# A change to a kernel

A Trainium2 kernel in raw Bass. Each change is traced through the code before it is run; then its result is given, and at the end why.

## The inputs

The reference program's inputs, by name, type and shape:

~~~text
x: float32 [32, 256, 256]
cond_1024: float32 [32, 256]
L0_cond_router_w: float32 [8, 256]
L0_cond_router_t_w: float32 [8, 256]
L0_cond_router_bias: float32 [8]
L0_cond_sw1: float32 [512, 256]
L0_cond_sw3: float32 [512, 256]
L0_cond_sw2: float32 [256, 512]
L0_cond_rw1: float32 [8, 128, 256]
L0_cond_rw2: float32 [8, 256, 128]
L1_cond_Wx: float32 [256, 256]
L1_cond_Wh: float32 [256, 256]
L1_cond_b: float32 [256]
~~~

## The kernel

This version passes the check below.

~~~python
from contextlib import ExitStack
import concourse.bass as bass
from concourse import mybir
F32 = mybir.dt.float32
F32R = mybir.dt.float32r
BF16 = mybir.dt.bfloat16
F16 = mybir.dt.float16
ALU = mybir.AluOpType
ACT = mybir.ActivationFunctionType
AX = mybir.AxisListType
P = 128
BATCH, TIME, DIM = 32, 256, 256
EXPERTS = 8
HIDDEN_SHARED = 512
STEPS = 16
TOK = STEPS * BATCH
CHUNKS = TIME // STEPS
KT = DIM // P
SHARED = HIDDEN_SHARED // P
BLOCKS = SHARED + EXPERTS
TILES = 2 * SHARED + EXPERTS
LAG = 4
EPS = 1e-9
H_SCALE = 2.0 ** 12
W_SCALE = 2.0 ** 13
PRODUCTS = [[0, 1], [0]]
EXPONENT = 0x7F800000
BIAS_ROWS = 96
RING = [0, 1, 2] * 5 + [1]
W1, W3, W2, R1, R2, WX = 0, 1024, 2048, 3072, 5120, 7168
W_COLS = 7680
GROUP = 1024
GROUPS = [(a, min(a + GROUP, W_COLS)) for a in range(0, W_COLS, GROUP)]
WH, COND, RW, RT, RB, RANK = 0, 512, 576, 592, 608, 616
S_COLS = 624
DOWN = {0: [(10, (0, 1), 1)], 1: [(11, (0, 1), 1)],
        4: [(0, (0,), 0)], 5: [(0, (1,), 0)], 6: [(1, (0,), 0)], 7: [(1, (1,), 0)],
        8: [(2, (0, 1), 0)], 9: [(3, (0, 1), 0)],
        **{10 + e: [(4 + e, (0, 1), 0)] for e in range(6)}}
ROUTER_OPS = 27
SCALE_OPS, WH_OPS, B_OPS = 5, 5, 11
LOGIT_OPS = 3
def moe_rnn(nc, x_in, w_in, s_in, b_in, scratch, out):
    with ExitStack() as ctx:
        def sb(name, shape, dt=F32):
            return ctx.enter_context(nc.sbuf_tensor(name, shape, dt))
        def pb(name, shape):
            return ctx.enter_context(nc.psum_tensor(name, shape, F32))
        def sem(name):
            return ctx.enter_context(nc.semaphore(name))
        w_raw = sb("w_raw", [P, W_COLS - 4 * GROUP])
        w_hi = sb("w_hi", [P, W_COLS], F32R)
        w_lo = sb("w_lo", [P, W_COLS], F32R)
        small = sb("small", [P, S_COLS])
        x = [sb(f"x{p}", [P, KT, TOK]) for p in range(2)]
        x_hi = [sb(f"x_hi{p}", [P, KT, TOK], F32R) for p in range(2)]
        x_lo = [sb(f"x_lo{p}", [P, KT, TOK], F32R) for p in range(2)]
        x1 = [sb(f"x1_{p}", [P, KT, TOK]) for p in range(2)]
        x1_hi = sb("x1_hi", [P, KT, TOK], F32R)
        x1_lo = sb("x1_lo", [P, KT, TOK], F32R)
        h = [sb(f"h{p}", [P, KT, TOK]) for p in range(2)]
        h_part = [[sb(f"h_part{n}_{s}", [P, KT, BATCH], F16) for s in range(2)] for n in range(2)]
        wh_part = [sb(f"wh_part{n}", [P, KT * DIM], F16) for n in range(2)]
        row_max = sb("row_max", [P, 1])
        wh_max = sb("wh_max", [P, 1])
        wh_inv = sb("wh_inv", [P, 1])
        x_factor = sb("x_factor", [P, 1])
        tanh_scale = sb("tanh_scale", [P, 1])
        wh_rest = sb("wh_rest", [P, KT * DIM])
        b_raw = sb("b_raw", [BIAS_ROWS, DIM])
        b_part = [sb(f"b_part{n}", [BIAS_ROWS, DIM], BF16) for n in range(3)]
        b_rows = sb("b_rows", [BIAS_ROWS, DIM], BF16)
        ones = sb("ones", [BIAS_ROWS, TOK], BF16)
        gate_bc = [sb(f"gate_bc{p}", [P, EXPERTS, TOK]) for p in range(2)]
        g = [sb(f"g{i}", [P, TOK]) for i in range(2)]
        u = sb("u", [P, TOK])
        hs = [sb(f"hs{i}", [P, TOK]) for i in range(2)]
        hs_hi = [sb(f"hs_hi{i}", [P, TOK], F32R) for i in range(3)]
        hs_lo = [sb(f"hs_lo{i}", [P, TOK], F32R) for i in range(3)]
        rw_pad = sb("rw_pad", [P, KT, P], F32R)
        t_bias = sb("t_bias", [BATCH, EXPERTS])
        route_t = sb("route_t", [BATCH, STEPS, 32])
        logit = sb("logit", [BATCH, STEPS, EXPERTS])
        score = sb("score", [BATCH, STEPS, EXPERTS])
        sel = sb("sel", [BATCH, STEPS, EXPERTS])
        hit = sb("hit", [BATCH, STEPS, EXPERTS])
        first = sb("first", [BATCH, STEPS, EXPERTS])
        second = sb("second", [BATCH, STEPS, EXPERTS])
        top = sb("top", [BATCH, STEPS])
        den = sb("den", [BATCH, STEPS])
        inv = sb("inv", [BATCH, STEPS])
        big = sb("big", [BATCH, STEPS])
        comb = sb("comb", [BATCH, STEPS, 32])
        comb_t = [sb(f"comb_t{p}", [32, TOK]) for p in range(2)]
        gelu_probe = sb("gelu_probe", [BATCH, 1])
        up = [pb(f"up{i}", [P, TOK]) for i in range(3)]
        acc = [pb(f"acc{m}", [P, TOK]) for m in range(KT)]
        rec = pb("rec", [P, KT, TOK])
        route = pb("route", [P, 512])
        small_loaded = sem("small_loaded")
        w_loaded = [sem(f"w_loaded{i}") for i in range(len(GROUPS))]
        x_loaded = [sem(f"x_loaded{p}") for p in range(2)]
        comb_stored = sem("comb_stored")
        gate_loaded = [sem(f"gate_loaded{p}") for p in range(2)]
        out_stored = [sem(f"out_stored{p}") for p in range(2)]
        w_hi_done = sem("w_hi_done")
        w_lo_done = sem("w_lo_done")
        w_rest_done = sem("w_rest_done")
        rw_cleared = sem("rw_cleared")
        rw_hi_done = sem("rw_hi_done")
        rw_lo_done = sem("rw_lo_done")
        comb_cleared = sem("comb_cleared")
        x_hi_done = sem("x_hi_done")
        x_lo_done = sem("x_lo_done")
        t_bias_done = sem("t_bias_done")
        t_bias_copied = sem("t_bias_copied")
        route_done = sem("route_done")
        score_done = sem("score_done")
        router_step = sem("router_step")
        up_done = sem("up_done")
        down_done = sem("down_done")
        act_done = sem("act_done")
        u_done = sem("u_done")
        hs_done = sem("hs_done")
        hi_done = sem("hi_done")
        lo_done = sem("lo_done")
        x1_done = sem("x1_done")
        x1_hi_done = sem("x1_hi_done")
        x1_lo_done = sem("x1_lo_done")
        wx_done = sem("wx_done")
        rec_done = sem("rec_done")
        h_done = sem("h_done")
        part_done = [sem(f"part{n}_done") for n in range(2)]
        b_loaded = sem("b_loaded")
        row_max_done = sem("row_max_done")
        wh_max_done = sem("wh_max_done")
        scale_step = sem("scale_step")
        wx_scaled = sem("wx_scaled")
        wh_step = sem("wh_step")
        b_step = sem("b_step")
        out_done = sem("out_done")
        block = ctx.enter_context(nc.Block())
        def schedule(eng, prologue, body):
            prologue()
            body(0, 0, new=True, one=False, two=False, nxt=True)
            body(1, 1, new=True, one=True, two=False, nxt=True)
            body(2, 0, new=True, one=True, two=True, nxt=True)
            with eng.Fori(1, CHUNKS // 2 - 1) as pair:
                body(pair * 2 + 1, 1, new=True, one=True, two=True, nxt=True)
                body(pair * 2 + 2, 0, new=True, one=True, two=True, nxt=True)
            body(CHUNKS - 1, 1, new=True, one=True, two=True, nxt=False)
            body(CHUNKS, 0, new=False, one=True, two=True, nxt=False)
            body(CHUNKS + 1, 1, new=False, one=False, two=True, nxt=False)
        def steps_of(c, i, one, two):
            if known(c, CHUNKS - 1):
                if i < LAG:
                    return [(2, STEPS - LAG + i)]
                if i < 8:
                    return [(1, i - LAG)]
                r = i - LAG + (i - 7) // 2
                return [(1, r)] if i % 2 else [(1, r), (1, r + 1)]
            if i < LAG:
                return [(2, STEPS - LAG + i)] if two and not known(c, CHUNKS) else []
            return [(1, i - LAG)] if one else []
        def raw(n):
            a, b = GROUPS[n]
            if R1 <= a < WX:
                return gate_bc[1][:, :, :].rearrange("p e n -> p (e n)")[:, a - R1:b - R1]
            return w_raw[:, a:b] if a < R1 else w_raw[:, a - 4 * GROUP:b - 4 * GROUP]
        def known(c, n):
            return isinstance(c, int) and c == n
        def below(c, n):
            return isinstance(c, int) and c < n
        def nth(c, par):
            return c * 8 + (16 - 8 * par)
        @block.sync
        def _(sp):
            def load_x(c, par):
                sp.dma_start(x[par][:, :, :], x_in[bass.ts(c, P), :].rearrange("p (k n) -> p k n", k=KT)
                             ).then_inc(x_loaded[par], 16)
            def load_w(n):
                a, b = GROUPS[n]
                sp.dma_start(raw(n), w_in[:, a:b]).then_inc(w_loaded[n], 16)
            def gates(c, par):
                sp.wait_ge(router_step, c * ROUTER_OPS + ROUTER_OPS)
                if not below(c, 2):
                    sp.wait_ge(gate_loaded[par], nth(c - 2, par))
                rows = scratch[par * EXPERTS:(par + 1) * EXPERTS, :]
                sp.dma_start(rows, comb_t[par][0:EXPERTS, :]).then_inc(comb_stored, 16)
                sp.wait_ge(comb_stored, c * 16 + 16)
                if not below(c, 2):
                    sp.wait_ge(hs_done, c * BLOCKS - BLOCKS)
                if known(c, 1):
                    sp.wait_ge(w_rest_done, 5)
                flat = rows.rearrange("(o e) n -> o (e n)", o=1)
                sp.dma_start(gate_bc[par][:, :, :].rearrange("p e n -> p (e n)"),
                             flat.broadcast_to([P, EXPERTS * TOK])).then_inc(gate_loaded[par], 16)
            def prologue():
                load_x(0, 0)
                load_w(0)
                load_w(1)
                load_x(1, 1)
                for n in range(2, len(GROUPS)):
                    load_w(n)
            def body(c, par, new, one, two, nxt):
                if known(c, 0):
                    gates(0, 0)
                if nxt and not known(c, 0):
                    sp.wait_ge(x1_done, c * KT)
                    load_x(c + 1, 1 - par)
                if two:
                    sp.wait_ge(out_done, c - 1)
                    sp.dma_start(out[bass.ts(c - 2, P), :].rearrange("p (k n) -> p k n", k=KT),
                                 x1[par][:, :, :]).then_inc(out_stored[par], 16)
                if nxt:
                    gates(c + 1, 1 - par)
            schedule(sp, prologue, body)
            for par in range(2):
                sp.wait_ge(out_stored[par], 16 * (CHUNKS // 2))
        @block.tensor
        def _(pe):
            def three(dst, col, hi, lo, start, stop, inc=None):
                wh, wl = w_hi[:, col:col + P], w_lo[:, col:col + P]
                pe.matmul(dst, wh, hi, start=start, stop=False, skip_group_check=True)
                pe.matmul(dst, wh, lo, start=False, stop=False, skip_group_check=True)
                mm = pe.matmul(dst, wl, hi, start=False, stop=stop, skip_group_check=True)
                if inc is not None:
                    mm.then_inc(inc, 1)
            def router(c, par):
                if known(c, 0):
                    pe.wait_ge(rw_lo_done, 1)
                    pe.wait_ge(t_bias_copied, 1)
                else:
                    pe.wait_ge(router_step, c * ROUTER_OPS + (1 - ROUTER_OPS))
                pe.wait_ge(x_lo_done, c + 1)
                for k in range(KT):
                    for part in (x_hi, x_lo):
                        mm = pe.matmul(route[:, :], rw_pad[:, k, :], part[par][:, k, :],
                                       start=(k == 0 and part is x_hi),
                                       stop=(k == KT - 1 and part is x_lo))
                mm.then_inc(route_done, 1)
            def recur(q, r):
                cols = slice(r * BATCH, (r + 1) * BATCH)
                if known(q, 0) and r == 0:
                    pe.wait_ge(wh_step, 1)
                    for m in range(KT):
                        for k in range(KT):
                            mm = pe.matmul(rec[:, m, cols],
                                           small[:, WH + k * DIM + m * P:WH + k * DIM + (m + 1) * P],
                                           small[:, COND + k * BATCH:COND + (k + 1) * BATCH],
                                           start=False, stop=(k == KT - 1), skip_group_check=True)
                    mm.then_inc(rec_done, 1)
                    return
                if known(q, 0) and r == 1:
                    pe.wait_ge(wh_step, WH_OPS)
                for n in range(2):
                    pe.wait_ge(part_done[n], q * STEPS + r)
                    for m in range(KT):
                        for k in range(KT):
                            for w in PRODUCTS[n]:
                                mm = pe.matmul(rec[:, m, cols],
                                               wh_part[w][:, k * DIM + m * P:k * DIM + (m + 1) * P],
                                               h_part[n][(r - 1) % 2][:, k, :], start=False,
                                               stop=(n == 1 and k == KT - 1 and w == PRODUCTS[1][-1]),
                                               skip_group_check=True)
                mm.then_inc(rec_done, 1)
            def input_part(q):
                if known(q, 0):
                    pe.wait_ge(b_step, B_OPS)
                else:
                    pe.wait_ge(h_done, q * STEPS)
                for m in range(KT):
                    pe.matmul(rec[:, m, :], b_rows[:, m * P:(m + 1) * P], ones[:, :],
                              start=True, stop=False, skip_group_check=True)
                for k in range(KT):
                    pe.wait_ge(x1_lo_done, q * KT + (k + 1))
                    for m in range(KT):
                        last = k == KT - 1 and m == KT - 1
                        three(rec[:, m, :], WX + k * DIM + m * P, x1_hi[:, k, :], x1_lo[:, k, :],
                              False, False, wx_done if last else None)
            def up_waits(c, i):
                back, prev = 0, i - 1
                while RING[prev % TILES] != RING[i]:
                    prev -= 1
                if prev < 0:
                    back, prev = 1, prev + TILES
                if not (known(c, 0) and back):
                    if prev >= 2 * SHARED:
                        pe.wait_ge(act_done, c * BLOCKS + (prev - SHARED + 1 - back * BLOCKS))
                    elif prev % 2:
                        pe.wait_ge(hs_done, c * BLOCKS + (prev // 2 + 1 - back * BLOCKS))
                    else:
                        pe.wait_ge(u_done, c * SHARED + (prev // 2 + 1 - back * SHARED))
                if i == 0:
                    pe.wait_ge(x_lo_done, c + 1)
                if known(c, 0):
                    if i < 2:
                        pe.wait_ge(w_lo_done, i + 1)
                    if i in (8, 12):
                        pe.wait_ge(w_rest_done, i // 4)
            def up_tile(c, i, par, ks):
                if ks[0] == 0:
                    up_waits(c, i)
                for k in ks:
                    if i < 2 * SHARED:
                        col = (W3 if i % 2 else W1) + k * HIDDEN_SHARED + (i // 2) * P
                    else:
                        col = R1 + (i - 2 * SHARED) * DIM + k * P
                    three(up[RING[i]][:, :], col, x_hi[par][:, k, :], x_lo[par][:, k, :],
                          k == 0, k == KT - 1, up_done if k == KT - 1 else None)
            def down(c, b, ms):
                if ms[0] == 0:
                    pe.wait_ge(lo_done, c * BLOCKS + (b + 1))
                    if b == 0 and not known(c, 0):
                        pe.wait_ge(x1_done, c * KT)
                    if known(c, 0) and b in (0, 4, 8):
                        pe.wait_ge(w_rest_done, {0: 1, 4: 4, 8: 5}[b])
                for m in ms:
                    col = (W2 + b * DIM if b < SHARED else R2 + (b - SHARED) * DIM) + m * P
                    three(acc[m][:, :], col, hs_hi[b % 3][:, :], hs_lo[b % 3][:, :],
                          b == 0, b == BLOCKS - 1, down_done if m == KT - 1 else None)
            def prologue():
                pe.wait_ge(small_loaded, 16)
                for k in range(KT):
                    mm = pe.matmul(route[0:BATCH, 0:EXPERTS],
                                   small[:, COND + k * BATCH:COND + (k + 1) * BATCH],
                                   small[:, RT + k * EXPERTS:RT + (k + 1) * EXPERTS],
                                   start=(k == 0), stop=(k == KT - 1))
                mm.then_inc(t_bias_done, 1)
                router(0, 0)
            def body(c, par, new, one, two, nxt):
                for i in range(STEPS):
                    steps = steps_of(c, i, one, two)
                    for back, r in steps[:1]:
                        recur(c - back, r)
                    if new and i == 3:
                        up_tile(c, 3, par, (1,))
                    elif new:
                        up_tile(c, i, par, (0, 1))
                    if new and i == 2:
                        up_tile(c, 3, par, (0,))
                    for back, r in steps[1:]:
                        recur(c - back, r)
                    if i == LAG + 2 and nxt:
                        router(c + 1, 1 - par)
                    for b, ms, back in DOWN.get(i, []):
                        if back and one:
                            down(c - 1, b, ms)
                        if not back and new:
                            down(c, b, ms)
                    if i == LAG - 1 and one:
                        if known(c, 1):
                            pe.wait_ge(w_rest_done, 6)
                        input_part(c - 1)
            schedule(pe, prologue, body)
        @block.scalar
        def _(act):
            def split_w(n):
                a, b = GROUPS[n]
                act.wait_ge(w_loaded[n], 16)
                if n == len(GROUPS) - 1:
                    act.wait_ge(wx_scaled, 1)
                act.copy(w_hi[:, a:b], raw(n)).then_inc(w_hi_done, 1)
            def split_x(c, par):
                act.wait_ge(x_loaded[par], nth(c, par))
                if not below(c, 2):
                    act.wait_ge(up_done, c * TILES - TILES)
                act.copy(x_hi[par][:, :, :], x[par][:, :, :]).then_inc(x_hi_done, 1)
            def squash(c, b):
                tile = 2 * b if b < SHARED else b + SHARED
                act.wait_ge(up_done, c * TILES + (tile + 1))
                if not (known(c, 0) and b < 2):
                    act.wait_ge(hs_done, c * BLOCKS + (b - 1))
                if b < SHARED:
                    ins = act.activation(g[b % 2][:, :], up[RING[tile]][:, :], ACT.Tanh, scale=0.5)
                else:
                    ins = act.activation(g[b % 2][:, :], up[RING[tile]][:, :], ACT.Gelu)
                ins.then_inc(act_done, 1)
            def high(c, b):
                act.wait_ge(hs_done, c * BLOCKS + (b + 1))
                if not (known(c, 0) and b < 3):
                    act.wait_ge(down_done, c * BLOCKS + (b - 2))
                act.copy(hs_hi[b % 3][:, :], hs[b % 2][:, :]).then_inc(hi_done, 1)
            def recur(q, r, par):
                if r == 0 and not below(q, 2):
                    act.wait_ge(out_done, q - 1)
                act.wait_ge(rec_done, q * STEPS + (r + 1))
                if known(q, 0) and r == 0:
                    act.wait_ge(scale_step, SCALE_OPS)
                cols = slice(r * BATCH, (r + 1) * BATCH)
                act.activation(h[par][:, :, cols], rec[:, :, cols], ACT.Tanh, scale=tanh_scale[:, :]
                               ).then_inc(h_done, 1)
            def sigmoid(c):
                act.wait_ge(router_step, c * ROUTER_OPS + LOGIT_OPS)
                act.activation(score[:, :, :], logit[:, :, :], ACT.Sigmoid).then_inc(score_done, 1)
            def load_gelu(c):
                act.wait_ge(score_done, c + 1)
                act.activation(gelu_probe[:, :], score[:, 0, 0:1], ACT.Gelu)
            def prologue():
                act.dma_start(small[:, :], s_in[:, :]).then_inc(small_loaded, 16)
                act.dma_start(b_raw[:, :], b_in.broadcast_to([BIAS_ROWS, DIM])).then_inc(b_loaded, 16)
                act.wait_ge(rw_cleared, 1)
                act.wait_ge(small_loaded, 16)
                act.copy(rw_pad[:, :, 0:EXPERTS],
                         small[:, RW:RW + KT * EXPERTS].rearrange("p (k e) -> p k e", k=KT)
                         ).then_inc(rw_hi_done, 1)
                split_x(0, 0)
                split_w(0)
                split_w(1)
                sigmoid(0)
            def body(c, par, new, one, two, nxt):
                for i in range(STEPS):
                    if i == 0 and one:
                        squash(c - 1, BLOCKS - 1)
                    if new and i in (1, 3, 5, 7):
                        squash(c, i // 2)
                    if new and i > 8:
                        squash(c, SHARED + i - 9)
                    steps = steps_of(c, i, one, two)
                    for back, r in steps[:1]:
                        recur(c - back, r, par if back == 2 else 1 - par)
                    if i == 0 and one:
                        high(c - 1, BLOCKS - 1)
                    if i == 2 and one:
                        for k in range(KT):
                            act.wait_ge(x1_done, c * KT - KT + (k + 1))
                            if not known(c, 1):
                                act.wait_ge(wx_done, c - 1)
                            act.copy(x1_hi[:, k, :], x1[1 - par][:, k, :]).then_inc(x1_hi_done, 1)
                    if new and i in (3, 4, 6, 8):
                        high(c, {3: 0, 4: 1, 6: 2, 8: 3}[i])
                    if new and i > 8:
                        high(c, SHARED + i - 9)
                    for back, r in steps[1:]:
                        recur(c - back, r, par if back == 2 else 1 - par)
                    if i == 4 and nxt:
                        split_x(c + 1, 1 - par)
                    if known(c, 0):
                        if i in (0, 2, 3, 5, 6, 14):
                            split_w({0: 2, 2: 3, 3: 4, 5: 5, 6: 6, 14: 7}[i])
                    if i == 7 and nxt:
                        sigmoid(c + 1)
                    if i == 8 and nxt:
                        load_gelu(c + 1)
            schedule(act, prologue, body)
        @block.gpsimd
        def _(pool):
            pool.memset(rw_pad[:, :, :].bitcast(F32), 0.0).then_inc(rw_cleared, 1)
            pool.memset(comb[:, :, :], 0.0).then_inc(comb_cleared, 1)
            pool.memset(b_rows[:, :], 0.0).then_inc(b_step, 1)
            pool.memset(ones[:, :], 1.0).then_inc(b_step, 1)
            def low_w(n):
                a, b = GROUPS[n]
                pool.wait_ge(w_hi_done, n + 1)
                pool.tensor_tensor(w_lo[:, a:b], raw(n), w_hi[:, a:b].bitcast(F32), ALU.subtract
                                   ).then_inc(w_rest_done, 1)
            low_w(2)
            pool.wait_ge(row_max_done, 1)
            nc.gpsimd.partition_all_reduce(wh_max[:, :], row_max[:, :], P, bass.bass_isa.ReduceOp.max
                                           ).then_inc(wh_max_done, 1)
            for n in range(3, len(GROUPS) - 1):
                low_w(n)
            pool.wait_ge(scale_step, SCALE_OPS)
            pool.wait_ge(w_loaded[-1], 16)
            pool.tensor_scalar(raw(len(GROUPS) - 1), raw(len(GROUPS) - 1), x_factor[:, :], None, ALU.mult
                               ).then_inc(wx_scaled, 1)
            wh = small[:, WH:WH + KT * DIM]
            pool.tensor_scalar(wh, wh, x_factor[:, :], None, ALU.mult).then_inc(wh_step, 1)
            pool.wait_ge(b_loaded, 16)
            pool.tensor_scalar(b_raw[:, :], b_raw[:, :], x_factor[0:BIAS_ROWS, :], None, ALU.mult
                               ).then_inc(b_step, 1)
            pool.wait_ge(wh_step, 1)
            pool.tensor_scalar(wh_rest[:, :], wh, 1.0 / H_SCALE, None, ALU.mult).then_inc(wh_step, 1)
            pool.wait_ge(wh_step, 2)
            pool.tensor_copy(wh_part[0][:, :], wh_rest[:, :]).then_inc(wh_step, 1)
            pool.wait_ge(wh_step, 3)
            pool.tensor_tensor(wh_rest[:, :], wh_rest[:, :], wh_part[0][:, :], ALU.subtract
                               ).then_inc(wh_step, 1)
            pool.wait_ge(wh_step, 4)
            pool.tensor_copy(wh_part[1][:, :], wh_rest[:, :]).then_inc(wh_step, 1)
            for n in range(3):
                pool.wait_ge(b_step, 3 + 2 * n)
                pool.tensor_copy(b_part[n][:, :], b_raw[:, :]).then_inc(b_step, 1)
                if n < 2:
                    pool.wait_ge(b_step, 4 + 2 * n)
                    pool.tensor_tensor(b_raw[:, :], b_raw[:, :], b_part[n][:, :], ALU.subtract
                                       ).then_inc(b_step, 1)
            pool.wait_ge(b_step, 8)
            for n in range(3):
                if n:
                    pool.wait_ge(b_step, 8 + n)
                pool.tensor_copy(b_rows[32 * n:32 * n + 1, :], b_part[n][32 * n:32 * n + 1, :]
                                 ).then_inc(b_step, 1)
            pool.wait_ge(b_step, B_OPS)
            low_w(len(GROUPS) - 1)
        @block.vector
        def _(dve):
            def low_w(n):
                a, b = GROUPS[n]
                dve.wait_ge(w_hi_done, n + 1)
                dve.tensor_tensor(w_lo[:, a:b], raw(n), w_hi[:, a:b].bitcast(F32), ALU.subtract
                                  ).then_inc(w_lo_done, 1)
            def low_x(c, par):
                dve.wait_ge(x_hi_done, c + 1)
                dve.tensor_tensor(x_lo[par][:, :, :], x[par][:, :, :], x_hi[par][:, :, :].bitcast(F32),
                                  ALU.subtract).then_inc(x_lo_done, 1)
            def half_silu(c, j):
                dve.wait_ge(act_done, c * BLOCKS + (j + 1))
                if j:
                    dve.wait_ge(hs_done, c * BLOCKS + j)
                dve.scalar_tensor_tensor(out=u[:, :], in0=g[j % 2][:, :], scalar=1.0,
                                         in1=up[RING[2 * j]][:, :], op0=ALU.add, op1=ALU.mult
                                         ).then_inc(u_done, 1)
            def shared_product(c, j):
                dve.wait_ge(u_done, c * SHARED + (j + 1))
                dve.wait_ge(up_done, c * TILES + (2 * j + 2))
                dve.scalar_tensor_tensor(out=hs[j % 2][:, :], in0=u[:, :], scalar=0.5,
                                         in1=up[RING[2 * j + 1]][:, :], op0=ALU.mult, op1=ALU.mult
                                         ).then_inc(hs_done, 1)
            def routed_product(c, e, par):
                b = SHARED + e
                if e == 0:
                    dve.wait_ge(gate_loaded[par], nth(c, par))
                dve.wait_ge(act_done, c * BLOCKS + (b + 1))
                dve.tensor_tensor(hs[b % 2][:, :], g[b % 2][:, :], gate_bc[par][:, e, :], ALU.mult
                                  ).then_inc(hs_done, 1)
            def low(c, b):
                dve.wait_ge(hi_done, c * BLOCKS + (b + 1))
                dve.tensor_tensor(hs_lo[b % 3][:, :], hs[b % 2][:, :], hs_hi[b % 3][:, :].bitcast(F32),
                                  ALU.subtract).then_inc(lo_done, 1)
            def each(a):
                return a.rearrange("p (t o) -> p t o", o=1).broadcast_to([BATCH, STEPS, EXPERTS])
            def per_expert(a):
                return a.rearrange("p (o e) -> p o e", o=1).broadcast_to([BATCH, STEPS, EXPERTS])
            def logits(c):
                base = c * ROUTER_OPS
                dve.wait_ge(route_done, c + 1)
                if known(c, 0):
                    dve.wait_ge(t_bias_copied, 1)
                dve.transpose(route_t[:, :, :].rearrange("p s r -> p (s r)"), route[0:32, :]
                              ).then_inc(router_step, 1)
                dve.wait_ge(router_step, base + 1)
                dve.tensor_tensor(logit[:, :, :], route_t[:, :, 0:EXPERTS],
                                  route_t[:, :, EXPERTS:2 * EXPERTS], ALU.add).then_inc(router_step, 1)
                dve.wait_ge(router_step, base + 2)
                dve.tensor_tensor(logit[:, :, :], logit[:, :, :], per_expert(t_bias[:, :]), ALU.add
                                  ).then_inc(router_step, 1)
            def selection(c):
                dve.wait_ge(score_done, c + 1)
                dve.tensor_tensor(sel[:, :, :], score[:, :, :],
                                  per_expert(small[0:BATCH, RB:RB + EXPERTS]), ALU.add
                                  ).then_inc(router_step, 1)
            def reach(c, n):
                base = c * ROUTER_OPS + n
                dve.wait_ge(router_step, base)
                dve.tensor_reduce(top[:, :], sel[:, :, :], AX.X, ALU.max).then_inc(router_step, 1)
                dve.wait_ge(router_step, base + 1)
                dve.tensor_tensor(hit[:, :, :], sel[:, :, :], each(top[:, :]), ALU.is_equal
                                  ).then_inc(router_step, 1)
                dve.wait_ge(router_step, base + 2)
                dve.tensor_tensor(hit[:, :, :], hit[:, :, :],
                                  per_expert(small[0:BATCH, RANK:RANK + EXPERTS]), ALU.mult
                                  ).then_inc(router_step, 1)
            def lowest(c, n, one):
                base = c * ROUTER_OPS + n
                dve.wait_ge(router_step, base)
                dve.tensor_reduce(top[:, :], hit[:, :, :], AX.X, ALU.max).then_inc(router_step, 1)
                dve.wait_ge(router_step, base + 1)
                dve.tensor_tensor(one[:, :, :], hit[:, :, :], each(top[:, :]), ALU.is_equal
                                  ).then_inc(router_step, 1)
            def strike_first(c):
                dve.wait_ge(router_step, c * ROUTER_OPS + 9)
                dve.scalar_tensor_tensor(out=sel[:, :, :], in0=first[:, :, :], scalar=-3.0e38,
                                         in1=sel[:, :, :], op0=ALU.mult, op1=ALU.add
                                         ).then_inc(router_step, 1)
            def picked_sum(c):
                base = c * ROUTER_OPS
                dve.wait_ge(router_step, base + 15)
                dve.tensor_tensor(second[:, :, :], first[:, :, :], second[:, :, :], ALU.add
                                  ).then_inc(router_step, 1)
                dve.wait_ge(router_step, base + 16)
                if known(c, 0):
                    dve.wait_ge(comb_cleared, 1)
                dve.tensor_tensor(comb[:, :, 0:EXPERTS], second[:, :, :], score[:, :, :], ALU.mult
                                  ).then_inc(router_step, 1)
                dve.wait_ge(router_step, base + 17)
                dve.tensor_reduce(den[:, :], comb[:, :, 0:EXPERTS], AX.X, ALU.add
                                  ).then_inc(router_step, 1)
                dve.wait_ge(router_step, base + 18)
                dve.tensor_scalar(inv[:, :], den[:, :], EPS, None, ALU.add).then_inc(router_step, 1)
                dve.tensor_scalar(big[:, :], den[:, :], EPS, None, ALU.is_gt).then_inc(router_step, 1)
            def factors(c):
                base = c * ROUTER_OPS
                dve.wait_ge(router_step, base + 19)
                dve.reciprocal(inv[:, :], inv[:, :]).then_inc(router_step, 1)
                dve.wait_ge(router_step, base + 21)
                dve.tensor_tensor(inv[:, :], inv[:, :], big[:, :], ALU.mult).then_inc(router_step, 1)
                dve.tensor_scalar(big[:, :], big[:, :], -0.5, 0.5, ALU.mult, ALU.add
                                  ).then_inc(router_step, 1)
            def combine(c, par):
                base = c * ROUTER_OPS
                dve.wait_ge(router_step, base + 23)
                dve.tensor_tensor(comb[:, :, 0:EXPERTS], comb[:, :, 0:EXPERTS], each(inv[:, :]), ALU.mult
                                  ).then_inc(router_step, 1)
                dve.tensor_tensor(second[:, :, :], second[:, :, :], each(big[:, :]), ALU.mult
                                  ).then_inc(router_step, 1)
                dve.wait_ge(router_step, base + 25)
                dve.tensor_tensor(comb[:, :, 0:EXPERTS], comb[:, :, 0:EXPERTS], second[:, :, :], ALU.add
                                  ).then_inc(router_step, 1)
                dve.wait_ge(router_step, base + 26)
                if not below(c, 2):
                    dve.wait_ge(comb_stored, c * 16 - 16)
                dve.transpose(comb_t[par][:, :], comb[:, :, :].rearrange("p t e -> p (t e)")
                              ).then_inc(router_step, 1)
            def routing(c, par, piece):
                if piece == 0:
                    selection(c)
                    reach(c, 4)
                if piece == 1:
                    lowest(c, 7, first)
                    strike_first(c)
                if piece == 2:
                    reach(c, 10)
                if piece == 3:
                    lowest(c, 13, second)
                if piece == 4:
                    picked_sum(c)
                if piece == 5:
                    factors(c)
                if piece == 6:
                    combine(c, par)
            def residual(c, par, m):
                if m == 0:
                    dve.wait_ge(down_done, c * BLOCKS + BLOCKS)
                    if not below(c, 2):
                        dve.wait_ge(out_stored[par], nth(c - 2, par))
                dve.scalar_tensor_tensor(out=x1[par][:, m, :], in0=acc[m][:, :], scalar=1.0 / 3.0,
                                         in1=x[par][:, m, :], op0=ALU.mult, op1=ALU.add
                                         ).then_inc(x1_done, 1)
            def low_x1(c, par, k):
                dve.wait_ge(x1_hi_done, c * KT + (k + 1))
                dve.tensor_tensor(x1_lo[:, k, :], x1[par][:, k, :], x1_hi[:, k, :].bitcast(F32),
                                  ALU.subtract).then_inc(x1_lo_done, 1)
            def output(c, par):
                dve.wait_ge(h_done, c * STEPS + STEPS)
                dve.tensor_tensor(x1[par][:, :, :], x1[par][:, :, :], h[par][:, :, :], ALU.add
                                  ).then_inc(out_done, 1)
            def split_h(q, r, par):
                if not (known(q, CHUNKS - 1) and r == STEPS - 1):
                    cols = slice(r * BATCH, (r + 1) * BATCH)
                    parts = [h_part[n][r % 2][:, :, :] for n in range(2)]
                    dve.wait_ge(h_done, q * STEPS + (r + 1))
                    dve.tensor_scalar(parts[0], h[par][:, :, cols], H_SCALE, None, ALU.mult
                                      ).then_inc(part_done[0], 1)
                    dve.wait_ge(part_done[0], q * STEPS + (r + 1))
                    dve.scalar_tensor_tensor(out=parts[1], in0=h[par][:, :, cols], scalar=H_SCALE,
                                             in1=parts[0], op0=ALU.mult, op1=ALU.subtract
                                             ).then_inc(part_done[1], 1)
            def factors_of_wh():
                i32 = mybir.dt.int32
                dve.wait_ge(wh_max_done, 1)
                dve.tensor_scalar(wh_max[:, :], wh_max[:, :], 2.0 ** -30, 2.0 ** 90, ALU.max, ALU.min
                                  ).then_inc(scale_step, 1)
                dve.wait_ge(scale_step, 1)
                dve.tensor_scalar(wh_max[:, :].bitcast(i32), wh_max[:, :].bitcast(i32), EXPONENT, None,
                                  ALU.bitwise_and).then_inc(scale_step, 1)
                dve.wait_ge(scale_step, 2)
                dve.tensor_scalar(wh_inv[:, :].bitcast(i32), wh_max[:, :].bitcast(i32), -1.0,
                                  float(254 << 23), ALU.mult, ALU.add).then_inc(scale_step, 1)
                dve.tensor_scalar(tanh_scale[:, :], wh_max[:, :], 1.0 / (H_SCALE * W_SCALE), None,
                                  ALU.mult).then_inc(scale_step, 1)
                dve.wait_ge(scale_step, 3)
                dve.tensor_scalar(x_factor[:, :], wh_inv[:, :], H_SCALE * W_SCALE, None, ALU.mult
                                  ).then_inc(scale_step, 1)
            def prologue():
                dve.wait_ge(t_bias_done, 1)
                dve.tensor_copy(t_bias[:, :], route[0:BATCH, 0:EXPERTS]).then_inc(t_bias_copied, 1)
                dve.wait_ge(rw_hi_done, 1)
                dve.tensor_tensor(rw_pad[:, :, EXPERTS:2 * EXPERTS],
                                  small[:, RW:RW + KT * EXPERTS].rearrange("p (k e) -> p k e", k=KT),
                                  rw_pad[:, :, 0:EXPERTS].bitcast(F32), ALU.subtract
                                  ).then_inc(rw_lo_done, 1)
                low_x(0, 0)
                low_w(0)
                logits(0)
                low_w(1)
                routing(0, 0, 0)
                dve.tensor_reduce(row_max[:, :], small[:, WH:WH + KT * DIM], AX.X, ALU.max,
                                  apply_absolute_value=True).then_inc(row_max_done, 1)
            def body(c, par, new, one, two, nxt):
                for i in range(STEPS):
                    steps = steps_of(c, i, one, two)
                    if i == 0 and one:
                        routed_product(c - 1, EXPERTS - 1, 1 - par)
                    if i == 2 and one:
                        residual(c - 1, 1 - par, 0)
                    if i > 8 and new:
                        routed_product(c, i - 9, par)
                    for back, r in steps[:1]:
                        split_h(c - back, r, par if back == 2 else 1 - par)
                    if i == 0 and one:
                        low(c - 1, BLOCKS - 1)
                    if i == 2 and one:
                        residual(c - 1, 1 - par, 1)
                        low_x1(c - 1, 1 - par, 0)
                        low_x1(c - 1, 1 - par, 1)
                    if i in (2, 4, 6, 8) and new:
                        shared_product(c, i // 2 - 1)
                    if i in (1, 3, 5, 7) and new:
                        half_silu(c, i // 2)
                    if i in (3, 4, 6, 8) and new:
                        low(c, {3: 0, 4: 1, 6: 2, 8: 3}[i])
                    if i > 8 and new:
                        low(c, SHARED + i - 9)
                    for back, r in steps[1:]:
                        split_h(c - back, r, par if back == 2 else 1 - par)
                    if i == 3 and two:
                        output(c - 2, par)
                    if i == 4 and nxt:
                        low_x(c + 1, 1 - par)
                    if known(c, 0):
                        for piece in {1: (1,), 2: (2, 3), 3: (4,), 4: (5, 6)}.get(i, ()):
                            routing(0, 0, piece)
                        if i == 8:
                            factors_of_wh()
                    if i == 6 and nxt:
                        logits(c + 1)
                    if i >= 8 and i < 15 and nxt:
                        routing(c + 1, 1 - par, i - 8)
            schedule(dve, prologue, body)
def kernel(x, cond_1024, L0_cond_router_w, L0_cond_router_t_w, L0_cond_router_bias, L0_cond_sw1,
           L0_cond_sw3, L0_cond_sw2, L0_cond_rw1, L0_cond_rw2, L1_cond_Wx, L1_cond_Wh, L1_cond_b):
    import numpy as np
    import concourse.bacc as bacc
    from concourse.bass_utils import run_bass_kernel_spmd
    def rows(a):
        a = np.asarray(a).reshape(KT, P, -1)
        return a.transpose(1, 0, 2).reshape(P, -1)
    def cols(a):
        return rows(np.asarray(a).T)
    x_np = np.asarray(x).reshape(BATCH, CHUNKS, STEPS, KT, P).transpose(1, 4, 3, 2, 0)
    x_np = np.ascontiguousarray(x_np).reshape(CHUNKS * P, KT * TOK)
    sw2, rw1, rw2 = np.asarray(L0_cond_sw2), np.asarray(L0_cond_rw1), np.asarray(L0_cond_rw2)
    w_np = np.concatenate([
        cols(L0_cond_sw1), cols(L0_cond_sw3),
        sw2.T.reshape(SHARED, P, DIM).transpose(1, 0, 2).reshape(P, -1),
        rw1.reshape(EXPERTS, P, KT, P).transpose(3, 0, 2, 1).reshape(P, -1),
        rw2.transpose(2, 0, 1).reshape(P, -1),
        rows(L1_cond_Wx)], axis=1)
    bias = np.broadcast_to(np.asarray(L0_cond_router_bias)[None, :], (P, EXPERTS))
    rank = np.broadcast_to(np.arange(EXPERTS, 0, -1, dtype=np.float32)[None, :], (P, EXPERTS))
    s_np = np.concatenate([rows(L1_cond_Wh), cols(cond_1024), cols(L0_cond_router_w), cols(L0_cond_router_t_w),
                           bias, rank], axis=1)
    nc = bacc.Bacc("TRN2", target_bir_lowering=False, num_devices=1)
    arrays = {"x_in": x_np, "w_in": np.ascontiguousarray(w_np), "s_in": np.ascontiguousarray(s_np),
              "b_in": np.asarray(L1_cond_b).reshape(1, DIM)}
    ins = [nc.dram_tensor(n, a.shape, F32, kind="ExternalInput").ap() for n, a in arrays.items()]
    scratch = nc.dram_tensor("scratch", (2 * EXPERTS, TOK), F32, kind="Internal").ap()
    out = nc.dram_tensor("out", (CHUNKS * P, KT * TOK), F32, kind="ExternalOutput").ap()
    moe_rnn(nc, *ins, scratch, out)
    got = run_bass_kernel_spmd(nc, [arrays], core_ids=[0]).results[0]["out"]
    got = got.reshape(CHUNKS, P, KT, STEPS, BATCH).transpose(4, 0, 3, 2, 1)
    return np.ascontiguousarray(got).reshape(BATCH, TIME, DIM)
~~~

## The check

Each version is built for the chip and then run in the instruction-level simulator with its race detector on. The run must end, and the outputs must be finite and agree with the reference within bounds. A version can fail by a data race, a semaphore race, a deadlock, NaN or inf, wrong values, a read of memory that it has not written, or a refusal by the build. The simulator fills memory that was never written with NaN and refuses most reads of bytes that still belong to an earlier tile.

## Change 1, to the kernel above

~~~diff
--- before.py
+++ after.py
@@ -38,6 +38,7 @@
         8: [(2, (0, 1), 0)], 9: [(3, (0, 1), 0)],
         **{10 + e: [(4 + e, (0, 1), 0)] for e in range(6)}}
 ROUTER_OPS = 27
+FIRST_GATES = 2
 SCALE_OPS, WH_OPS, B_OPS = 5, 5, 11
 LOGIT_OPS = 3
 def moe_rnn(nc, x_in, w_in, s_in, b_in, scratch, out):
@@ -102,6 +103,7 @@
         x_loaded = [sem(f"x_loaded{p}") for p in range(2)]
         comb_stored = sem("comb_stored")
         gate_loaded = [sem(f"gate_loaded{p}") for p in range(2)]
+        first_gates_loaded = sem("first_gates_loaded")
         out_stored = [sem(f"out_stored{p}") for p in range(2)]
         w_hi_done = sem("w_hi_done")
         w_lo_done = sem("w_lo_done")
@@ -193,8 +195,13 @@
                 if known(c, 1):
                     sp.wait_ge(w_rest_done, 5)
                 flat = rows.rearrange("(o e) n -> o (e n)", o=1)
-                sp.dma_start(gate_bc[par][:, :, :].rearrange("p e n -> p (e n)"),
-                             flat.broadcast_to([P, EXPERTS * TOK])).then_inc(gate_loaded[par], 16)
+                into = gate_bc[par][:, :, :].rearrange("p e n -> p (e n)")
+                early = FIRST_GATES * TOK if known(c, 0) else 0
+                if early:
+                    sp.dma_start(into[:, 0:early], flat[:, 0:early].broadcast_to([P, early])
+                                 ).then_inc(first_gates_loaded, 16)
+                sp.dma_start(into[:, early:], flat[:, early:].broadcast_to([P, EXPERTS * TOK - early])
+                             ).then_inc(gate_loaded[par], 16)
             def prologue():
                 load_x(0, 0)
                 load_w(0)
@@ -363,8 +370,6 @@
                 act.copy(w_hi[:, a:b], raw(n)).then_inc(w_hi_done, 1)
             def split_x(c, par):
                 act.wait_ge(x_loaded[par], nth(c, par))
-                if not below(c, 2):
-                    act.wait_ge(up_done, c * TILES - TILES)
                 act.copy(x_hi[par][:, :, :], x[par][:, :, :]).then_inc(x_hi_done, 1)
             def squash(c, b):
                 tile = 2 * b if b < SHARED else b + SHARED
@@ -400,6 +405,7 @@
                 act.dma_start(small[:, :], s_in[:, :]).then_inc(small_loaded, 16)
                 act.dma_start(b_raw[:, :], b_in.broadcast_to([BIAS_ROWS, DIM])).then_inc(b_loaded, 16)
                 act.wait_ge(rw_cleared, 1)
+                act.activation(gelu_probe[:, :], rw_pad[0:BATCH, 0, 0:1].bitcast(F32), ACT.Gelu)
                 act.wait_ge(small_loaded, 16)
                 act.copy(rw_pad[:, :, 0:EXPERTS],
                          small[:, RW:RW + KT * EXPERTS].rearrange("p (k e) -> p k e", k=KT)
@@ -433,8 +439,8 @@
                         high(c, SHARED + i - 9)
                     for back, r in steps[1:]:
                         recur(c - back, r, par if back == 2 else 1 - par)
-                    if i == 4 and nxt:
-                        split_x(c + 1, 1 - par)
+                    if i == 4 and known(c, 0):
+                        split_x(1, 1)
                     if known(c, 0):
                         if i in (0, 2, 3, 5, 6, 14):
                             split_w({0: 2, 2: 3, 3: 4, 5: 5, 6: 6, 14: 7}[i])
@@ -454,45 +460,57 @@
                 pool.wait_ge(w_hi_done, n + 1)
                 pool.tensor_tensor(w_lo[:, a:b], raw(n), w_hi[:, a:b].bitcast(F32), ALU.subtract
                                    ).then_inc(w_rest_done, 1)
-            low_w(2)
-            pool.wait_ge(row_max_done, 1)
-            nc.gpsimd.partition_all_reduce(wh_max[:, :], row_max[:, :], P, bass.bass_isa.ReduceOp.max
-                                           ).then_inc(wh_max_done, 1)
-            for n in range(3, len(GROUPS) - 1):
-                low_w(n)
-            pool.wait_ge(scale_step, SCALE_OPS)
-            pool.wait_ge(w_loaded[-1], 16)
-            pool.tensor_scalar(raw(len(GROUPS) - 1), raw(len(GROUPS) - 1), x_factor[:, :], None, ALU.mult
-                               ).then_inc(wx_scaled, 1)
-            wh = small[:, WH:WH + KT * DIM]
-            pool.tensor_scalar(wh, wh, x_factor[:, :], None, ALU.mult).then_inc(wh_step, 1)
-            pool.wait_ge(b_loaded, 16)
-            pool.tensor_scalar(b_raw[:, :], b_raw[:, :], x_factor[0:BIAS_ROWS, :], None, ALU.mult
-                               ).then_inc(b_step, 1)
-            pool.wait_ge(wh_step, 1)
-            pool.tensor_scalar(wh_rest[:, :], wh, 1.0 / H_SCALE, None, ALU.mult).then_inc(wh_step, 1)
-            pool.wait_ge(wh_step, 2)
-            pool.tensor_copy(wh_part[0][:, :], wh_rest[:, :]).then_inc(wh_step, 1)
-            pool.wait_ge(wh_step, 3)
-            pool.tensor_tensor(wh_rest[:, :], wh_rest[:, :], wh_part[0][:, :], ALU.subtract
-                               ).then_inc(wh_step, 1)
-            pool.wait_ge(wh_step, 4)
-            pool.tensor_copy(wh_part[1][:, :], wh_rest[:, :]).then_inc(wh_step, 1)
-            for n in range(3):
-                pool.wait_ge(b_step, 3 + 2 * n)
-                pool.tensor_copy(b_part[n][:, :], b_raw[:, :]).then_inc(b_step, 1)
-                if n < 2:
-                    pool.wait_ge(b_step, 4 + 2 * n)
-                    pool.tensor_tensor(b_raw[:, :], b_raw[:, :], b_part[n][:, :], ALU.subtract
-                                       ).then_inc(b_step, 1)
-            pool.wait_ge(b_step, 8)
-            for n in range(3):
-                if n:
-                    pool.wait_ge(b_step, 8 + n)
-                pool.tensor_copy(b_rows[32 * n:32 * n + 1, :], b_part[n][32 * n:32 * n + 1, :]
-                                 ).then_inc(b_step, 1)
-            pool.wait_ge(b_step, B_OPS)
-            low_w(len(GROUPS) - 1)
+            def split_x(c, par):
+                pool.wait_ge(x_loaded[par], nth(c, par))
+                pool.wait_ge(up_done, c * TILES - TILES)
+                pool.tensor_copy(x_hi[par][:, :, :], x[par][:, :, :]).then_inc(x_hi_done, 1)
+                pool.wait_ge(x_hi_done, c + 1)
+                pool.tensor_tensor(x_lo[par][:, :, :], x[par][:, :, :], x_hi[par][:, :, :].bitcast(F32),
+                                   ALU.subtract).then_inc(x_lo_done, 1)
+            def prologue():
+                low_w(2)
+                pool.wait_ge(row_max_done, 1)
+                nc.gpsimd.partition_all_reduce(wh_max[:, :], row_max[:, :], P, bass.bass_isa.ReduceOp.max
+                                               ).then_inc(wh_max_done, 1)
+                for n in range(3, len(GROUPS) - 1):
+                    low_w(n)
+                pool.wait_ge(scale_step, SCALE_OPS)
+                pool.wait_ge(w_loaded[-1], 16)
+                pool.tensor_scalar(raw(len(GROUPS) - 1), raw(len(GROUPS) - 1), x_factor[:, :], None, ALU.mult
+                                   ).then_inc(wx_scaled, 1)
+                wh = small[:, WH:WH + KT * DIM]
+                pool.tensor_scalar(wh, wh, x_factor[:, :], None, ALU.mult).then_inc(wh_step, 1)
+                pool.wait_ge(b_loaded, 16)
+                pool.tensor_scalar(b_raw[:, :], b_raw[:, :], x_factor[0:BIAS_ROWS, :], None, ALU.mult
+                                   ).then_inc(b_step, 1)
+                pool.wait_ge(wh_step, 1)
+                pool.tensor_scalar(wh_rest[:, :], wh, 1.0 / H_SCALE, None, ALU.mult).then_inc(wh_step, 1)
+                pool.wait_ge(wh_step, 2)
+                pool.tensor_copy(wh_part[0][:, :], wh_rest[:, :]).then_inc(wh_step, 1)
+                pool.wait_ge(wh_step, 3)
+                pool.tensor_tensor(wh_rest[:, :], wh_rest[:, :], wh_part[0][:, :], ALU.subtract
+                                   ).then_inc(wh_step, 1)
+                pool.wait_ge(wh_step, 4)
+                pool.tensor_copy(wh_part[1][:, :], wh_rest[:, :]).then_inc(wh_step, 1)
+                for n in range(3):
+                    pool.wait_ge(b_step, 3 + 2 * n)
+                    pool.tensor_copy(b_part[n][:, :], b_raw[:, :]).then_inc(b_step, 1)
+                    if n < 2:
+                        pool.wait_ge(b_step, 4 + 2 * n)
+                        pool.tensor_tensor(b_raw[:, :], b_raw[:, :], b_part[n][:, :], ALU.subtract
+                                           ).then_inc(b_step, 1)
+                pool.wait_ge(b_step, 8)
+                for n in range(3):
+                    if n:
+                        pool.wait_ge(b_step, 8 + n)
+                    pool.tensor_copy(b_rows[32 * n:32 * n + 1, :], b_part[n][32 * n:32 * n + 1, :]
+                                     ).then_inc(b_step, 1)
+                pool.wait_ge(b_step, B_OPS)
+                low_w(len(GROUPS) - 1)
+            def body(c, par, new, one, two, nxt):
+                if nxt and not known(c, 0):
+                    split_x(c + 1, 1 - par)
+            schedule(pool, prologue, body)
         @block.vector
         def _(dve):
             def low_w(n):
@@ -519,7 +537,9 @@
                                          ).then_inc(hs_done, 1)
             def routed_product(c, e, par):
                 b = SHARED + e
-                if e == 0:
+                if known(c, 0) and e == 0:
+                    dve.wait_ge(first_gates_loaded, 16)
+                if e == (FIRST_GATES if known(c, 0) else 0):
                     dve.wait_ge(gate_loaded[par], nth(c, par))
                 dve.wait_ge(act_done, c * BLOCKS + (b + 1))
                 dve.tensor_tensor(hs[b % 2][:, :], g[b % 2][:, :], gate_bc[par][:, e, :], ALU.mult
@@ -716,8 +736,8 @@
                         split_h(c - back, r, par if back == 2 else 1 - par)
                     if i == 3 and two:
                         output(c - 2, par)
-                    if i == 4 and nxt:
-                        low_x(c + 1, 1 - par)
+                    if i == 4 and known(c, 0):
+                        low_x(1, 1)
                     if known(c, 0):
                         for piece in {1: (1,), 2: (2, 3), 3: (4,), 4: (5, 6)}.get(i, ()):
                             routing(0, 0, piece)
~~~

### Trace

**Step 1. Hunks in order.**
- New constant `FIRST_GATES = 2` and new semaphore `first_gates_loaded`.
- `gates`: the broadcast into `gate_bc[par]` becomes two DMAs for c=0, columns 0:1024 and 1024:4096. For other c it stays one DMA with `early = 0`.
- ACT `split_x`: the `up_done` wait goes. The calls remain for chunks 0 and 1 only.
- ACT prologue: a Gelu activation reads `rw_pad[0:32, 0, 0:1]` and writes `gelu_probe`.
- Pool: its straight code becomes `prologue`, and a new `split_x` produces `x_hi`, `x_lo` for chunks 2 to 15 through `schedule`. It touches `x_hi_done`, `x_lo_done`, `up_done`, `x_loaded`.
- DVE: `routed_product` waits change for c=0, and `low_x` remains for chunks 0 and 1 only.

**Step 2. The split gate broadcast.** `flat` is [1, 4096]. The early slice [1, 1024] is broadcast to [128, 1024], and `into[:, 0:1024]` is experts 0 and 1 of 512 columns each. The rest is [128, 3072]. For c>0, `into[:, 0:]` is the whole width, as before. Both DMAs follow `sp.wait_ge(comb_stored, 16)`, so both read scratch rows after they land. They write disjoint columns, so their lack of mutual order does no harm.

**Step 3. Do the consumers wait for the right half?** `routed_product(0, 0)` waits `first_gates_loaded` 16. e=1 reads columns 512:1024, covered by the same DMA. e=2 meets `e == (FIRST_GATES if known(c, 0) else 0)` and waits `gate_loaded[0]` at nth(0,0) = 16. Expert 7 of chunk 0 is called from body(1), later on the same queue. For c=1, e=0 waits nth(1,1) = 8+8 = 16, and c=2 waits 32. The increments of `gate_loaded` are still 16 per chunk of a parity.

**Step 4. Is scratch rewritten while the early DMA still reads it?** In `gates(2, 0)` SP waits `gate_loaded[0]` 16, which names only the second DMA, and completion is not FIFO for one issuer in the Trainium skill's "DMA: Bandwidth & Descriptors". The first wait in that call is `router_step` at 2*27+27 = 81. DVE reaches 81 in `combine(2, 0)`, in body(1) at i=14, while it took `first_gates_loaded` in body(0) at i=9. The early DMA therefore precedes the scratch write through DVE. The same chain, with `hs_done` 12, protects `gate_bc[0]`.

**Step 5. The ACT probe.** `rw_pad` is cleared by the Pool memset and ACT waits `rw_cleared` first, so the bytes are 0.0. Input and output are [32, 1] in SBUF from partition 0, legal for ScalarE. The following `act.copy(rw_pad[:, :, 0:EXPERTS]...)` overwrites the element that the probe reads. Both are on ACT, a strict FIFO, with the read ahead of the write; the hazard the skill warns about on one engine is read-after-write, not this. DVE writes columns 8:16 only. `gelu_probe` is written again by `load_gelu(1)`, after `score_done` 2. That increment belongs to an ACT instruction behind the probe, and nobody reads `gelu_probe`.

**Step 6. Coverage of chunks.** ACT does chunk 0 in its prologue and `split_x(1, 1)` at i=4 of body(0). DVE does `low_x(0, 0)` and `low_x(1, 1)`. Pool's body(0) emits nothing; body(1) gives `split_x(2, 0)`; body(2) gives `split_x(3, 1)`. The loop with pair 1..6 runs c=3..14, giving chunks 4..15. body(15) has `nxt=False`. Every chunk is split exactly once with the proper parity.
Wait values: chunk 2 has `x_loaded[0]` 16+16 = 32; chunk 3 has 24+8 = 32; chunk 15 has 120+8 = 128, the eighth load of parity 1.

**Step 7. Operands on Pool.** `tensor_copy` F32 to F32R and a `tensor_tensor` subtract use SBUF only, 128 partitions, equal shapes [128, 2, 512]. No PSUM is named. The subtract reads what the copy wrote; consecutive Pool instructions need a semaphore in the cross-core case, and `pool.wait_ge(x_hi_done, c + 1)` is there. The residue is taken against the stored `x_hi`, so the pair still sums to x closely whichever engine rounds.

**Step 8. Two producers of one semaphore.** `x_hi_done` gets 1, 2 from ACT, then 3 onward from Pool. Could Pool's increment satisfy DVE's wait for 2? Pool first waits `up_done` 32-16 = 16. PE issues the tail of chunk 0's tiles after `router(1, 1)` at i=6, which waits `x_lo_done` 2. DVE posts that after its `x_hi_done` 2 wait. So both old counts and their early waits precede Pool. What of PE's wait for `x_lo_done` 2 at the start of body(1)? Pool also needs `x_loaded[0]` 32, issued after `x1_done` 2, which needs chunk 0's last down products on PE at i=1 of body(1), behind that wait. Both counters have ordered increments.

**Step 9. Overwrites of x_hi and x_lo.** `split_x(c)` waits `up_done` (c-1)*16, so all tiles of chunks up to c-2 are finished, c-2 being the previous owner of this parity. `router(c-2)` is earlier still on PE, whose matmuls complete in order. DVE's reads of `x_hi[0]`, `x_hi[1]` in `low_x` precede PE's use of `x_lo`. For chunk 9: `up_done` 128, tiles of chunks 0..7, and chunk 7 owned parity 1.

**Step 10. Reload of x against Pool's reads.** `load_x(c+1)` waits `x1_done` 2c, so residual(c-1) is done. Residual waits `down_done` 12c, whose matmuls follow PE's `x_lo_done` wait for chunk c-1, posted by Pool's subtract. Both Pool reads are thereby finished. DVE's own read of `x` in `residual` had its load order through `low_x`; now it comes through Pool, `x_lo_done`, PE and `down_done`.

**Step 11. Orders lost by removed waits.** ACT's deleted `up_done` 16c at i=4 is already implied by `squash(c-1, 11)` at i=0, whose tile 15 asks for 16(c-1)+16. DVE loses its `x_hi_done` wait at i=4. Its writes to `hs` rest on `hi_done`, to `logit` on `score_done`, to `x1` on `x1_hi_done` and `out_stored`, and to `h_part` on `h_done`; none used the lost wait.

**Step 12. Can it stall?** Pool ends its prologue with `low_w(7)`, which needs ACT's `split_w(7)` at i=14 of body(0). ACT needs `wx_scaled`, posted earlier by Pool. `x_lo_done` 3 is first demanded by `router(2)` at i=6 of body(1). Its inputs are `up_done` 16 and load 2, which needs residual(0) at i=2 of body(1), and SP's earlier `gates(1)` needs routing(1) from body(0). Nothing in that chain waits for PE past i=6. The last case, chunk 15, is asked for in body(14) and has the same shape. Pool finishes after it.

**Step 13. Weighing.** No fault was found. The riskiest new access is Pool's write of `x_hi[par]` while PE could still read it, closed by `pool.wait_ge(up_done, c * TILES - TILES)`. Next is the unwaited early DMA in SP, closed by SP's `router_step` wait. A small doubt remains over how the detector treats shared counters. The forecast is a pass.

Verdict before the run: it passes the check (chance of passing: 88 in 100).

### Result

The version failed with a data race.

~~~text
RaceCondition: Single-core race (core 0)
WRITE(rw_pad) without proper synchronization with prior op READ(rw_pad) which is Activation instruction #3, but this WRITE is only synchronized with Activation instructions through #0.
Prior Instruction I-3061 : ACT Activation wait:S[rw_cleared]>=1 out=[dt.float32@gelu_probe_set:[[1, 32], [1, 1]]] in=[dt.float32@rw_pad_set:[[256, 32], [1, 1]], 0, 1, 0] func=ActivationFunctionType.Gelu 
Current Instruction I-3063 : ACT TensorCopy wait:S[small_loaded]>=16 out=[dt.float32r@rw_pad_set:[[256, 128], [128, 2], [1, 8]]] in=[dt.float32@small_set+576:[[624, 128], [1, 16]]]  update:S[rw_hi_done]++1
~~~

## Trying a fix

The message names two ACT instructions. The prior one, I-3061, is the added Gelu probe, Activation instruction #3, which reads element 0 of `rw_pad` on 32 partitions. The current one, I-3063, is the `act.copy` into `rw_pad[:, :, 0:EXPERTS]`, whose write covers that element. The copy waits only `small_loaded`, and its known progress on ACT reaches #0. The probe posts nothing, so no wait can cover it. Step 5 saw this overlap and relied on ACT's queue order, which the check does not count as completion. The added probe line set the fault off. A repair can make the copy wait for the probe's completion. An increment on the probe and a wait before the copy do so directly, without resting on how finely strided accesses are compared. No other newly added access shows the same slip.

~~~diff
--- before.py
+++ after.py
@@ -105,4 +105,5 @@
         gate_loaded = [sem(f"gate_loaded{p}") for p in range(2)]
         first_gates_loaded = sem("first_gates_loaded")
+        probe_done = sem("probe_done")
         out_stored = [sem(f"out_stored{p}") for p in range(2)]
         w_hi_done = sem("w_hi_done")
@@ -406,5 +407,7 @@
                 act.dma_start(b_raw[:, :], b_in.broadcast_to([BIAS_ROWS, DIM])).then_inc(b_loaded, 16)
                 act.wait_ge(rw_cleared, 1)
-                act.activation(gelu_probe[:, :], rw_pad[0:BATCH, 0, 0:1].bitcast(F32), ACT.Gelu)
+                act.activation(gelu_probe[:, :], rw_pad[0:BATCH, 0, 0:1].bitcast(F32), ACT.Gelu
+                               ).then_inc(probe_done, 1)
+                act.wait_ge(probe_done, 1)
                 act.wait_ge(small_loaded, 16)
                 act.copy(rw_pad[:, :, 0:EXPERTS],
~~~

The copy now starts only after `probe_done` reaches 1, and the probe posts that on completion, so its read is finished before the write. The probe itself waits only `rw_cleared`, which Pool posts from its first instruction, so the new wait closes no cycle. One semaphore is added, with one increment and one wait. The remaining risk is a fault hidden by this early stop, mainly in Pool's share of `x_hi_done` and `x_lo_done`, whose orders hold when recounted. Chance of passing: 87 in 100.

The patched version passed the check.

The run confirms that `probe_done` cures the race in the simulator; it was not run on a chip. The cause's "no wait can cover it" is too wide: a wait on the increment of a later ACT compute instruction covers it, as `score_done` does for `gelu_probe`. The probe could also read `rw_pad` column 127, never rewritten after the memset; that version was not run.

## Why change 1 failed

For this write after a read the detector asked for a semaphore path that covers the read, although both are on one engine; that rule comes from the message. Before the change ACT read nothing from the padded router weights, so `rw_cleared`, which orders the Pool memset, was all that the copy's write needed; `small_loaded` covered its source.

On the chip, the Trainium skill's TensorE and PSUM pages call ScalarE's queue strict FIFO, and its VectorE page measures stale reads for a same-engine read-after-write. This pair is a write-after-read, and no chip run of it is shown. A wrong read could reach no output.

The trace in hindsight. Step 5 went wrong. It found the exact pair and the direction, then closed it with "Both are on ACT, a strict FIFO, with the read ahead of the write". That used queue order as completion order and took a warning about read-after-write for a rule of the race detector.

The printed code showed the lack beforehand: the probe has no `then_inc`, so the wait in front of the copy could not speak for it. The kernel elsewhere guards a same-engine overwrite of a read operand: `half_silu`, for j above 0, waits `hs_done` before `u` is rewritten. It does not do so everywhere: `factors` rewrites `big` directly behind the `tensor_tensor` that reads it, with no wait between, and that passed the check. Nothing printed explains why the detector accepts that pair and refuses this one.

Step 13 misplaced the riskiest access, naming the Pool overwrite of `x_hi`. The patched version leaves that overwrite as it was and passed.

To carry over. When a change adds a compute instruction that reads a buffer which a later instruction on the same engine overwrites, look, ahead of the overwrite, for an explicit drain of that engine or for a wait that is met by the read's own increment, by that of a later compute instruction on that engine, or by something downstream of either. A FIFO queue alone did not satisfy this race detector for that pair.
